# A change to a kernel

A Trainium2 kernel in raw Bass. Each change is traced through the code before it is run; then its result is given, and at the end why.

## The inputs

The reference program's inputs, by name, type and shape:

~~~text
L0_attn_x: float32 [4, 512, 128]
L0_attn_ln_g: float32 [128]
L0_attn_ln_b: float32 [128]
L0_attn_mh_g: float32 [8, 64]
L0_attn_mh_b: float32 [8, 64]
L0_attn_W_up_l: float32 [256, 128]
L0_attn_b_up_l: float32 [256]
L0_attn_W_up_r: float32 [512, 128]
L0_attn_b_up_r: float32 [512]
L0_attn_W_down: float32 [128, 512]
L0_attn_b_down: float32 [128]
L0_attn_conv_w: float32 [4]
L0_attn_conv_b: float32 []
L0_attn_W_skip: float32 [512, 256]
L0_attn_b_skip: float32 [512]
L0_attn_W_i: float32 [8, 256]
L0_attn_b_i: float32 [8]
L0_attn_W_f: float32 [8, 256]
L0_attn_b_f: float32 [8]
L0_attn_W_o: float32 [512, 256]
L0_attn_b_o: float32 [512]
L0_attn_W_q: float32 [512, 256]
L0_attn_b_q: float32 [512]
L0_attn_W_k: float32 [512, 256]
L0_attn_b_k: float32 [512]
L0_attn_W_v: float32 [512, 256]
L0_attn_b_v: float32 [512]
L0_ffn_w_router: float32 [128, 8]
L0_ffn_w1: float32 [8, 128, 512]
L0_ffn_b1: float32 [8, 512]
L0_ffn_w2: float32 [8, 512, 128]
L0_ffn_b2: float32 [8, 128]
~~~

## The kernel

This version passes the check below. Parts that the changes do not touch are left out, as marked.

~~~python
import math
from contextlib import ExitStack
import concourse.bass as bass
from concourse import mybir
F32 = mybir.dt.float32
F32R = mybir.dt.float32r
BF16 = mybir.dt.bfloat16
I32 = mybir.dt.int32
U32 = mybir.dt.uint32
ALU = mybir.AluOpType
ACT = mybir.ActivationFunctionType
AX_X = mybir.AxisListType.X
P = 128
D = 128
NT = 16
NB = 4
NC = 4
S = NC * P
NE = 8
# ... lines 20 to 23 left out
SLOT = D + 1
RING = 4
H = 8
HD = 64
HID = H * HD
# ... lines 29 to 35 stand in the diff
CAP = 15.0
NEG = -1.0e30
CONST = {}
_at = 0
for _n, _w in (("ident", 128), ("tri", 128), ("ones", 128), ("fill", 23), ("token", 16), ("rev", 8), ("thr", 16),
# ... lines 41 to 52 left out
class Steps:
    def __init__(self, eng, sem):
        self.eng, self.sem, self.base, self.n = eng, sem, 0, 0
# ... lines 56 to 58 left out
    def do(self, ins):
        self.did(ins)
        self.eng.wait_ge(self.sem, self.base + self.n)
    def settle(self):
        self.eng.wait_ge(self.sem, self.base + self.n)
    def loop(self, i, per):
        self.before = self.base + self.n
# ... lines 66 to 69 left out
def macaron(nc, x, consts, colpack, rowpack, w_router, w1, w2, b2, wul, wult, wurt, wqt, wkt, wskt, wvt, wot,
# ... lines 71 to 73 left out
    NFILL = -(-NSLOT // FROWS)
# ... lines 75 to 77 left out
    with ExitStack() as ctx:
        def sb(name, shape, dt=F32):
            return ctx.enter_context(nc.sbuf_tensor(name, shape, dt))
        def sem(name):
            return ctx.enter_context(nc.semaphore(name))
        bank = [ctx.enter_context(nc.psum_tensor(f"bank{i}", [P, 512], F32)) for i in range(8)]
        with ExitStack() as first:
            def whole(name, shape):
                return first.enter_context(nc.sbuf_tensor(name, shape, F32))
# ... lines 87 to 94 left out
        with ExitStack() as second:
            second.enter_context(nc.sbuf_tensor("BEFORE_XN1", [P, NE * FC * D + 4 * HID], F32))
            XN1 = second.enter_context(nc.sbuf_tensor("XN1", [P, NT, SLOT], F32))
# ... lines 98 to 104 left out
        X = sb("X", [P, NT, D])
# ... lines 106 to 108 left out
        W1 = sb("W1", [P, NE, W1C])
        B2 = sb("B2", [P, NE, D])
# ... lines 111 to 127 left out
        def const(name):
            a, w = CONST[name]
            return K[:, a:a + w]
# ... lines 131 to 138 left out
        XN = [XN0, XN1]
# ... lines 140 to 146 left out
        INCL = sb("INCL", [P, NE, NT])
        RK = sb("RK", [P, NT, NE])
# ... lines 149 to 152 left out
        EID, ROWNO = sb("EID", [P, 24], I32), sb("ROWNO", [P, 24], I32)
# ... lines 154 to 161 left out
        XBT = sb("XBT", [P, 2, P])
        W1R = sb("W1R", [P, 2, W1C])
# ... lines 164 to 214 left out
        OUT = sb("OUT", [P, HID])
        B2R = OUT[:, :].rearrange("p (j d) -> p j d", j=RING)
# ... lines 217 to 226 left out
        slots_filled = [sem(f"slots_filled_{f}") for f in range(2)]
        dve_step, pool_step = sem("dve_step"), sem("pool_step")
# ... lines 229 to 232 left out
        var_ready, rstd_ready, xn_ready = per_ffn("var_ready"), per_ffn("rstd_ready"), per_ffn("xn_ready")
# ... lines 234 to 236 left out
        ranks_full, pos_ready, scattered = per_ffn("ranks_full"), per_ffn("pos_ready"), per_ffn("scattered")
        scattered_early, roots_ready = sem("scattered_early"), sem("roots_ready")
        eid_ready, xb_loaded = per_ffn("eid_ready"), per_ffn_ring("xb_loaded")
        xbt_full, xbt_copied, w1_copied = per_ffn("xbt_full"), per_ffn("xbt_copied"), per_ffn("w1_copied")
# ... lines 241 to 251 left out
        pj_full, pj_free = sem("pj_full"), [sem(f"pj_free_{i}") for i in range(2)]
# ... lines 253 to 259 left out
        PJ = bank[0:2]
        TR, DM = bank[2], bank[3]
# ... lines 262 to 282 stand in the diff
            return dm_full, b * NDM + DM_USES.index(use) + 1
        def dm_read_at(b, use):
            return dm_free, b * NDM + DM_USES.index(use) + 2
        def tr_at(b, use):
            return b * NTR + TR_USES.index(use) + 1
        def tr_read_at(b, use):
            return tr_free, tr_at(b, use) + 1
# ... lines 290 to 298 stand in the diff
                for j in range(RING):
                    turn(RING * n + j, j, n)
            for j in range(NBLK % RING):
                turn(NBLK // RING * RING + j, j, NBLK // RING)
        GROUPS = [[(0, NT // 2), (NT // 2, NT)], [(0, NT - 4), (NT - 4, NT)]]
        TAIL = NBLK // RING * RING
        @block.sync
        def _(sp):
# ... lines 307 to 309 left out
            sp.dma_start(slots[0].rearrange("(p k) w -> p k w", p=P), FILL).then_inc(slots_filled[0], 16)
# ... lines 311 to 314 left out
            sp.dma_start(W1[:, :, :], w1).then_inc(ffn_loaded, 16)
            sp.dma_start(W2[:, :, :, :], w2).then_inc(ffn_loaded, 16)
            sp.dma_start(B2[:, :, :], b2.partition_broadcast(P)).then_inc(ffn_loaded, 16)
            for f in range(2):
                if f == 1:
                    for i in range(NFILL):
                        rows = slots[1][i * FROWS * P:(i + 1) * FROWS * P, :]
                        sp.dma_start(rows.rearrange("(p k) w -> p k w", p=P), FILL1[:, :, :]).then_inc(slots_filled[1], 16)
                    sp.wait_ge(*pj_full_at(NB - 1, "s3"))
# ... lines 324 to 330 left out
                def turn(k, j, n):
                    if isinstance(k, int) and k + RING >= NBLK:
                        return
                    sp.wait_ge(xbt_full[f], k + 1)
                    sp.wait_ge(idx_copied[f], k + 1)
                    if f == 1 and j == AHEAD - RING:
                        sp.wait_ge(eid_ready[f], 2)
                        sp.wait_ge(scattered[f], 16 * (NT - EARLY))
# ... lines 339 to 341 left out
                else:
                    sp.wait_ge(eid_ready[f], 1)
                first = [row_of(j) for j in range(RING)]
                if f == 1:
                    sp.wait_ge(scattered_early, 16 * EARLY)
# ... lines 347 to 353 left out
                for j in range(RING):
                    sp.wait_ge(y_sent[f][j], 16 * len(range(j, NBLK, RING)))
# ... lines 356 to 363 left out
        def _(pool):
            g = nc.gpsimd
            step = Steps(pool, pool_step)
# ... lines 367 to 376 left out
            step.settle()
            count(144, [[1, NC], [0, H]], 0, 0).then_inc(counted, 1)
            step.did(g.memset(FILL, 0.0))
            step.did(g.memset(FILL1[:, :, 0:D], 0.0))
            step.did(g.memset(FILL1[:, :, D:SLOT], 1.0e6))
            step.settle()
            def rstd(f, group):
# ... lines 384 to 391 stand in the diff
                                         in_=XN[f][:, t, :], in_offset=None).then_inc(done, 16)
            def ffn(f):
                if f == 0:
                    pool.wait_ge(first_loaded, 32)
                    g.tensor_copy(FILL[:, :, D], const("fill")).then_inc(fill_made, 1)
# ... lines 397 to 401 left out
                    pool.wait_ge(slots_filled[0], 16)
                    pool.wait_ge(pos_ready[0], 1)
                    pool.wait_ge(xn_ready[0], NT)
                    scatter(0, 0, NT, scattered[0])
                else:
                    pool.wait_ge(pos_ready[1], 2)
                    pool.wait_ge(xn_ready[1], NT)
# ... lines 409 to 419 left out
            def add_bdown(b):
                pool.wait_ge(u_ready, b + 1)
                g.tensor_tensor(UB[:, :, :], UB[:, :, :],
                                row("bdown", D).unsqueeze(1).to_broadcast([P, 4, D]), ALU.add).then_inc(ubd_ready, 1)
            def roots(b, c):
                pool.wait_ge(hvar_ready, b * NC + c + 1)
                g.tensor_tensor(HS[:, 3, :], HS[:, 2, :], MHALF[:, 0:H], ALU.pow).then_inc(roots_ready, 1)
            def head_norm(b, c):
# ... lines 428 to 432 left out
                step.do(g.tensor_tensor(H2[:, :, :], H2[:, :, :],
                                        row("mhg", HID).rearrange("p (h d) -> p h d", h=H), ALU.mult))
                pool.wait_ge(*pj_read_at(b, f"s{c}"))
                g.tensor_tensor(H2[:, :, :].rearrange("p h d -> p (h d)"), H2[:, :, :].rearrange("p h d -> p (h d)"),
                                SK[c], ALU.add).then_inc(hn_ready, 1)
            def sequence(b, last):
                if not last:
# ... lines 440 to 462 stand in the diff
            add_bdown(0)
            with pool.Fori(0, NB - 1) as b:
                step.loop(b, 3 * (NC - 1))
                sequence(b, False)
            step.looped(NB - 1)
            sequence(NB - 1, True)
            ffn(1)
        @block.scalar
        def _(act):
# ... lines 472 to 477 left out
            def xn_channels(f, q):
                if f == 0:
                    act.wait_ge(xt_full[f], q + 1)
                    done = xt_copied[f]
                elif q < 3:
                    act.wait_ge(*pj_full_at(NB - 1, f"xt{q}"))
                    done = pj_free[q % 2]
                else:
# ... lines 486 to 504 stand in the diff
                    for dst, src in ((WQT[:, :, :], wqt), (WKT[:, :, :], wkt), (WSKT[:, :, :], wskt),
                                     (WDT[:, :, :], wdt)):
                        act.dma_start(dst, src).then_inc(attn_loaded, 16)
                    act.wait_ge(consts_loaded, 16)
                    a.activation(IDB[:, :], ident, ACT.Copy)
                    a.activation(TRIB[:, :], const("tri"), ACT.Copy)
                    a.activation(ONESB[:, :], const("ones"), ACT.Copy)
                    a.activation(MASKB[:, :], const("mask"), ACT.Copy)
                    act.wait_ge(picks_ready, 1)
                    a.activation(SELQ[:, :, :].rearrange("p c (h s) -> p (c h) s", h=H),
                                 PICK[:, :, :].rearrange("p c h -> p (c h)").unsqueeze(2).to_broadcast([P, NC * H, P]),
                                 ACT.Copy).then_inc(constants_cast, 1)
                    act.wait_ge(fold_full, 2)
                    a.activation(WCH[:, :], bank[5][:, 0:256], ACT.Copy).then_inc(w_high, 1)
                    act.wait_ge(fold_full, 4)
# ... lines 520 to 528 stand in the diff
                        ins = a.activation(HT[:, j % 2, c, :], bank[2 + j % 2][:, c * P:(c + 1) * P], ACT.Relu,
                                           bias=W1R[:, j % 2, F + c:F + c + 1])
# ... lines 531 to 541 stand in the diff
                    exponentials(1)
            def head_in(b):
                act.wait_ge(*pj_full_at(b, "z"))
                a.activation(XTH[:, :], PJ[0][:, :], ACT.Copy).then_inc(xt_high, 1)
            def head_silu(b):
# ... lines 547 to 553 stand in the diff
                act.wait_ge(*pj_read_at(b, "x1"))
                a.activation(TH, YH, ACT.Tanh).then_inc(tanh_ready, 1)
            def round_xc(b):
                act.wait_ge(xc_ready, b + 2)
# ... lines 558 to 571 stand in the diff
                cols = DM[:, 0:2 * P].rearrange("p (i c r) -> p i c r", i=2, c=NC)
                per_chunk = DM[:, 2 * P:2 * P + 2 * NC * NP_].rearrange("p (i c m) -> p i c m", i=2, c=NC)
                a.activation(AC[:, :, :], cols[:, 0, :, 0:H], ACT.Copy)
                a.activation(EW[:, :, :], cols[:, 1, :, 0:H], ACT.Exp)
                a.activation(MINB[:, :, :], per_chunk[:, 1], ACT.Copy)
                a.activation(DEC[:, :, :], per_chunk[:, 0], ACT.Exp).then_inc(dm_free, 1)
# ... lines 578 to 584 stand in the diff
                elif what == "o":
                    a.activation(OT[:, c % 2, :], PJ[i][:, :], ACT.Tanh, scale=0.5).then_inc(pj_free[i], 1)
                elif what == "r":
                    a.activation(RTH[:, :], PJ[i][:, :], ACT.Tanh, scale=0.5).then_inc(rth_ready, 1)
                else:
                    a.activation(SK[c], PJ[i][:, :], ACT.Copy).then_inc(pj_free[i], 1)
            def decays(b, c, hf):
                n = b * NC + c
                act.wait_ge(pt_ready, 2 * n + 1)
                act.wait_ge(*dm_full_at(b, f"{('even', 'odd')[hf]}{c}"))
                for m in range(4):
                    h = 2 * m + hf
                    ins = a.activation(DT[:, hf, m, :], DM[:, m * P:(m + 1) * P], ACT.Exp, bias=AC[:, c, h:h + 1])
                ins.then_inc(dm_free, 1)
# ... lines 599 to 608 left out
            def out_t(b, c):
                act.wait_ge(*tr_full_at(b, f"o{c}"))
                a.activation(OUTT[:, :, :].rearrange("p m t -> p (m t)"), TR[:, :], ACT.Copy, scale=0.5)\
                    .then_inc(tr_free, 1)
            def chunk(b, c, last):
                nxt = (b, c + 1) if c < NC - 1 else None if last else (b + 1, 0)
                if c:
# ... lines 616 to 626 stand in the diff
                    take(*nxt, "o")
                state_decays(b, c)
                if c == NC - 1 and not last:
                    round_xc(b + 1)
                    head_gates(b + 1)
                if nxt:
# ... lines 633 to 643 stand in the diff
            def sequence(b, last):
                for c in range(NC):
# ... lines 646 to 662 left out
            def split_weights():
# ... lines 664 to 666 left out
                for high, weights, scale in ((WQH, WQT, 1.0), (WKH, WKT, HD ** -0.5), (WSKH, WSKT, 1.0)):
                    a.activation(high[:, :, :], weights[:, :, :], ACT.Copy, scale=scale).then_inc(w_high, 1)
# ... lines 669 to 687 left out
        def _(pe):
# ... lines 689 to 695 left out
            def xn_channels(f, q):
                if f == 0:
                    pe.wait_ge(x_loaded[q], 16)
# ... lines 699 to 705 stand in the diff
                    pe.wait_ge(xt_copied[f], q - 1)
                for j in range(4):
                    ins = t_.transpose(bank[q % 2][:, j * P:(j + 1) * P], X[:, 4 * q + j, :], ident)
                ins.then_inc(pj_full if f == 1 and q < 3 else xt_full[f], 1)
            def logits(f, q):
                if f == 0:
                    dst = bank[3]
                    pe.wait_ge(xt_copied[f], q + 1)
                    pe.wait_ge(router_ready, 1)
                else:
# ... lines 716 to 721 stand in the diff
            def early_logits(q):
                pe.wait_ge(*pj_read_at(NB - 1, f"xt{q}"))
                dst = pj_wait(NB - 1, "lg")
                for t in range(4 * q, 4 * q + 4):
                    ins = mm(dst[:, t * NE:(t + 1) * NE], XNT[:, q, t % 4 * P:(t % 4 + 1) * P], WRC[:, :])
                if q == 2:
                    ins.then_inc(pj_full, 1)
            def early_ranks():
                pe.wait_ge(onehot_ready[1], 1)
                pj_wait(NB - 1, "rk")
                oh = OH[:, 0:EARLY, :].rearrange("p t e -> p (t e)")
                n = EARLY * NE
                mm(EARLY_RANKS[:, 0:n], const("tri"), oh)
                mm(EARLY_RANKS[:, n:2 * n], const("ones"), oh).then_inc(pj_full, 1)
            def late_ranks():
                pe.wait_ge(onehot_ready[1], 2)
                pe.wait_ge(constants_cast, 1)
                n = NT - EARLY
                oh = OHB[:, :, :].rearrange("p t e -> p (t e)")
                mm(LATE_RANKS[:, 0:n * NE], TRIB[:, :], oh, True, False)
                for i in range(1, n):
                    mm(LATE_RANKS[:, i * NE:n * NE], ONESB[:, :], oh[:, 0:(n - i) * NE], False, i == n - 1)
                for i in range(n):
                    ins = mm(LATE_RANKS[:, n * NE:(n + 1) * NE], ONESB[:, :], oh[:, i * NE:(i + 1) * NE], i == 0, i == n - 1)
                ins.then_inc(ranks_full[1], 1)
            def ffn(f):
                if f == 0:
                    pe.wait_ge(first_loaded, 32)
                    mm(bank[3][:, 2 * P:2 * P + NE], const("ones"), WR[:, :]).then_inc(router_sum, 1)
                for q in range(3 * f, 4):
                    xn_channels(f, q)
# ... lines 753 to 761 stand in the diff
                    mm(bank[2][:, P:2 * P], const("ones"), oh).then_inc(ranks_full[f], 1)
# ... lines 763 to 765 left out
                    for j in range(2):
                        ins = mm(bank[4][:, j * D:(j + 1) * D], WULT[:, 3 + j * P:3 + (j + 1) * P], TZ[:, :])
# ... lines 768 to 771 left out
                    mm(bank[6][:, :], ident[0:1, :], row("br", HID)[0:1, :], False, True).then_inc(fold_full, 1)
                    pe.wait_ge(folds_ready, 3)
                    for i, w, bias in ((7, WVT, "bv"), (4, WOT, "bo")):
                        for j in range(2):
                            mm(bank[i][:, :], FOLD[:, j, :], w[:, j, :], j == 0, False)
                        mm(bank[i][:, :], ident[0:1, :], row(bias, HID)[0:1, :], False, True).then_inc(fold_full, 1)
# ... lines 778 to 786 left out
                pe.wait_ge(eid_ready[f], 1)
                def turn_x(k, j, n):
                    pe.wait_ge(xb_loaded[f][j], 16 * (n + 1))
                    t_.transpose(bank[j % 2][:, 0:P], XB[:, j, 0:D], ident).then_inc(xbt_full[f], 1)
                def up(k, j):
                    pe.wait_ge(xbt_copied[f], k + 1)
                    pe.wait_ge(w1_copied[f], k + 1)
# ... lines 794 to 798 left out
                def down(k, j, e):
# ... lines 800 to 803 left out
                    for c in range(FC):
                        ins = mm(bank[6 + j % 2][:, 0:D], HT[:, j % 2, c, :], W2[:, e, c, :], c == 0, c == FC - 1)
                    ins.then_inc(y_full[f], 1)
                def turn(k, j, n):
                    e = pe.value_load(EID[0:1, bass.ds(k, 1)], min_val=0, max_val=NE - 1)
                    if not (isinstance(k, int) and k + 2 >= NBLK):
                        turn_x(k + 2, (j + 2) % RING, n + (j + 2) // RING)
                    if not (isinstance(k, int) and k + 1 >= NBLK):
                        up(k + 1, (j + 1) % RING)
# ... lines 813 to 818 stand in the diff
                u = pj_uses(b).index(use)
                pe.wait_ge(pj_free[u % 2], b * (NPJ // 2) + u // 2 + 1)
                return PJ[u % 2]
            def dm_wait(b, use):
                pe.wait_ge(dm_free, b * NDM + DM_USES.index(use) + 1)
                return DM
            def tr_wait(b, use):
                pe.wait_ge(tr_free, tr_at(b, use))
# ... lines 827 to 833 left out
            def head_x(b):
                pe.wait_ge(*pj_read_at(b, "z"))
# ... lines 836 to 839 left out
            def head_gates(b):
                pe.wait_ge(xc_ready, b + 2)
                dst = pj_wait(b, "gates")
# ... lines 843 to 876 left out
            def project(b, c, what):
# ... lines 878 to 883 left out
                dst = pj_wait(b, f"{what}{c}")
# ... lines 885 to 889 left out
            def decays(b, c, hf):
                dm_wait(b, f"{('even', 'odd')[hf]}{c}")
                mm(DM[:, :], IDB[:, :], MASKB[:, :], True, False)
                for m in range(4):
                    h = 2 * m + hf
                    ins = mm(DM[:, m * P:(m + 1) * P], SELQ[:, c, h * P:(h + 1) * P], M3[:, :], False, m == 3)
                ins.then_inc(dm_full, 1)
# ... lines 897 to 901 left out
            def scores(b, c):
                if c == 0:
                    pe.wait_ge(*pj_read_at(b, "k2"))
                    pe.wait_ge(*pj_read_at(b, "k3"))
# ... lines 906 to 912 left out
            def from_state(b, c):
# ... lines 914 to 916 left out
                else:
                    pe.wait_ge(*tr_read_at(b, f"u{c - 1}"))
# ... lines 919 to 924 left out
            def to_state(b, c):
                pe.wait_ge(*pj_read_at(b, f"v{c}"))
                pe.wait_ge(*tr_read_at(b, f"k{c}"))
# ... lines 928 to 932 left out
            def values(b, c):
                pe.wait_ge(*pj_read_at(b, f"v{c}"))
# ... lines 935 to 951 left out
            def chunk(b, c, last):
                more = c < NC - 1
                nxt = (b, c + 1) if more else None if last else (b + 1, 0)
                if c:
                    decays(b, c, 0)
                    scores(b, c)
                else:
# ... lines 959 to 971 stand in the diff
                if nxt:
                    project(*nxt, "o")
                if more:
                    k_tokens(b, c + 1)
# ... lines 976 to 1001 stand in the diff
                head_columns(b)
                if between:
                    between()
                pe.wait_ge(m3_ready, b + 1)
                decays(b, 0, 0)
# ... lines 1007 to 1038 left out
        def _(dve):
            v = nc.vector
            step = Steps(dve, dve_step)
# ... lines 1042 to 1059 left out
            def layer_moments(f, group):
                lo, hi = GROUPS[f][group]
                for t in range(lo, hi):
                    if f == 0 and t % 4 == 0:
                        dve.wait_ge(x_loaded[t // 4], 16)
                    did(v.bn_stats(ST[:, t, :], X[:, t, :]))
                step.settle()
                moments(ST[:, lo:hi, :], LNA[:, :, lo:hi], D)
                v.tensor_scalar(LNA[:, 4, lo:hi], LNA[:, 3, lo:hi], 1e-5, None, ALU.add).then_inc(var_ready[f], 1)
# ... lines 1069 to 1072 left out
            def shift(f, group):
                lo, hi = GROUPS[f][group]
                dve.wait_ge(rstd_ready[f], group + 1)
# ... lines 1076 to 1108 left out
            def below_top(lo, hi, logits):
                return v.tensor_tensor(EX[:, lo:hi, :], logits, bc(RT[:, 0, lo:hi], [P, hi - lo, NE]), ALU.subtract)
            def scale_logits(f):
                v.tensor_tensor(EX[:, :, :], EX[:, :, :], bc(LNA[:, 5, :], [P, NT, NE]), ALU.mult).then_inc(shifted[f], 1)
            def early_choice():
# ... lines 1114 to 1120 stand in the diff
                did(v.tensor_scalar(CT[:, 0, :], const("rev"), -float(REGION * P), float(NE * REGION * P), ALU.mult, ALU.add))
                do(v.tensor_copy(TOTE[:, :, 0:EARLY], EARLY_RANKS[:, n:2 * n].rearrange("p (t e) -> p e t", e=NE)))
                do(v.tensor_tensor_scan(INCL[:, :, :].rearrange("p e t -> p (e t)"), const("reset16"),
                                        TOTE[:, :, :].rearrange("p e t -> p (e t)"), 0.0, ALU.mult, ALU.add))
                do(v.tensor_copy(CT[:, 1, :], INCL[:, :, EARLY - 1]))
            def early_route():
# ... lines 1127 to 1134 stand in the diff
            def early_blocks():
                do(v.tensor_tensor(CMP[:, :, :], bc(CT[:, 1, :], [P, NE, NT]),
                                   const("thr").unsqueeze(1).to_broadcast([P, NE, NT]), ALU.is_ge))
                do(v.tensor_reduce(CT[:, 2, :], CMP[:, :, :], AX_X, ALU.add))
                do(v.tensor_scalar(CT[:, 2, :], CT[:, 2, :], -1.0, None, ALU.add))
                do(v.tensor_tensor_scan(CT[:, 3, :], const("ones")[:, 0:NE], CT[:, 2, :], 0.0, ALU.mult, ALU.add))
                did(v.tensor_tensor(CT[:, 4, :], CT[:, 2, :], CT[:, 3, :], ALU.subtract))
                did(v.tensor_scalar(CT[:, 9, :], CT[:, 2, :], -1.0, float(REGION), ALU.mult, ALU.add))
                step.settle()
                do(v.tensor_scalar(CT[:, 4, :], CT[:, 4, :], float(AHEAD), 0.0, ALU.add, ALU.max))
                do(v.tensor_tensor(CT[:, 4, :], CT[:, 4, :], CT[:, 2, :], ALU.min))
                table(0, AHEAD, CT[:, 3, :])
                numbers(0, AHEAD)
            def numbers(at, n):
                did(v.tensor_scalar(ROWNO[:, at:at + n], ROWF[:, at:at + n], float(P), None, ALU.mult))
                do(v.tensor_scalar(EIDF[:, at:at + n], EIDF[:, at:at + n], float(NE - 1), None, ALU.min))
                v.tensor_copy(EID[:, at:at + n], EIDF[:, at:at + n]).then_inc(eid_ready[1], 1)
                dve.wait_ge(eid_ready[1], 2 if at else 1)
# ... lines 1153 to 1161 left out
            def late_route():
                n = NT - EARLY
                lgt = LATE_LOGITS[:, EARLY * NE:NT * NE].rearrange("p (t e) -> p t e", e=NE)
# ... lines 1165 to 1168 left out
                did(below_top(EARLY, NT, lgt))
                step.settle()
                dve.wait_ge(ranks_full[1], 1)
                do(v.tensor_tensor(RK[:, EARLY:NT, :], LATE_RANKS[:, 0:n * NE].rearrange("p (t e) -> p t e", e=NE),
                                   CT[:, 10, :].unsqueeze(1).to_broadcast([P, n, NE]), ALU.add))
                do(v.tensor_tensor(RK[:, EARLY:NT, :], RK[:, EARLY:NT, :], OHB[:, :, :], ALU.mult))
# ... lines 1175 to 1181 stand in the diff
                did(v.tensor_tensor(CT[:, 7, :], CT[:, 6, :], CT[:, 4, :], ALU.subtract))
                did(v.tensor_scalar(CT[:, 9, :], CT[:, 6, :], -1.0, float(REGION), ALU.mult, ALU.add))
# ... lines 1184 to 1189 stand in the diff
            def first_route():
                f = 0
                logits = bank[3][:, 0:NT * NE].rearrange("p (t e) -> p t e", e=NE)
# ... lines 1193 to 1211 left out
                v.tensor_copy(POS[:, :], RT[:, 4, :]).then_inc(pos_ready[f], 1)
# ... lines 1213 to 1219 left out
                v.tensor_copy(EID[:, :], EIDF[:, :]).then_inc(eid_ready[f], 1)
                dve.wait_ge(eid_ready[f], 1)
            def blocks(f):
                def copy_idx(k, j):
                    dve.wait_ge(xbt_full[f], k + 1)
                    if not (isinstance(k, int) and k < RING):
                        dve.wait_ge(y_sent[f][j], 4 * (k - j))
                    if f == 0:
                        v.tensor_copy(IDX[:, j:j + 1], XB[:, j, D:D + 1]).then_inc(idx_copied[f], 1)
# ... lines 1229 to 1232 left out
                def copy_w1(k, j):
                    e = dve.value_load(EID[0:1, bass.ds(k, 1)], min_val=0, max_val=NE - 1)
                    if not (isinstance(k, int) and k < 2):
                        dve.wait_ge(relu_act[f], k - 1)
                        dve.wait_ge(relu_dve[f], k - 1)
                    v.tensor_copy(B2R[:, j, :], B2[:, e, :])
                    v.tensor_copy(W1R[:, j % 2, :], W1[:, e, :]).then_inc(w1_copied[f], 1)
# ... lines 1240 to 1245 left out
                def add_b2(k, j):
                    dve.wait_ge(y_full[f], k + 1)
                    v.tensor_tensor(YB[:, j, :], bank[6 + j % 2][:, 0:D], B2R[:, j, :], ALU.add).then_inc(y_ready[f], 1)
                def turn(k, j, n):
                    def within(i):
                        return not (isinstance(k, int) and k + i >= NBLK)
                    if within(1):
                        relu(k + 1, (j + 1) % RING)
                        copy_idx(k + 1, (j + 1) % RING)
# ... lines 1255 to 1268 stand in the diff
                    scale_logits(1)
                    shares(1)
# ... lines 1271 to 1377 left out
            def scale_norm(b):
                dve.wait_ge(a_rstd, b + 1)
                v.tensor_tensor(ZB[:, :, 1:], UB[:, :, 1:], bc(LA[:, 7, :], [P, 4, D - 1]), ALU.mult).then_inc(z_ready, 1)
                dve.wait_ge(z_ready, b + 1)
                v.tensor_tensor(UB[:, :, :], UB[:, :, :], bc(LA[:, 6, :], [P, 4, D]), ALU.mult).then_inc(u_ready, 1)
# ... lines 1383 to 1396 left out
            def low_xt(b):
                dve.wait_ge(xt_high, b + 1)
                v.tensor_tensor(XTL[:, :], PJ[0][:, :], XTH[:, :].bitcast(F32), ALU.subtract).then_inc(pj_free[0], 1)
            def low_xc(b):
                dve.wait_ge(xc_high, b + 1)
                dve.wait_ge(*pj_full_at(b, "gates"))
# ... lines 1403 to 1410 left out
            def gate_scans(b):
                dve.wait_ge(*pj_read_at(b, "gates"))
# ... lines 1413 to 1440 left out
            def take_k(b, c):
                if c == 0:
                    dve.wait_ge(*dm_read_at(b, "columns"))
                dve.wait_ge(*tr_full_at(b, f"k{c}"))
                v.tensor_tensor(KW[:, c % 2, :, :], TR[:, :].rearrange("p (h d) -> p h d", h=H),
# ... lines 1446 to 1452 stand in the diff
                n = b * NC + c
                dve.wait_ge(st_full, 2 * n + hf + 1)
                dve.wait_ge(*dm_read_at(b, f"{('even', 'odd')[hf]}{c}"))
                v.tensor_tensor(PT[:, hf, :, :].rearrange("p m t -> p (m t)"), SB[hf][:, :],
                                DT[:, hf, :, :].rearrange("p m t -> p (m t)"), ALU.mult).then_inc(pt_ready, 1)
# ... lines 1458 to 1461 left out
            def new_state(b, c):
# ... lines 1463 to 1468 left out
                dve.wait_ge(*tr_read_at(b, f"u{c}"))
            def centre(b, c):
# ... lines 1471 to 1483 left out
                dve.wait_ge(*pj_read_at(b, f"o{c}"))
# ... lines 1485 to 1495 left out
            def norm_products(b, c):
                dve.wait_ge(roots_ready, b + c - 2 if c == 3 and not (isinstance(b, int) and b == NB - 1) else b + c - 1)
# ... lines 1498 to 1500 left out
                dve.wait_ge(*pj_read_at(b, f"s{c}"))
                v.tensor_tensor(flat, flat, SK[c], ALU.add).then_inc(hn_ready, 1)
            def gate(b, c):
                dve.wait_ge(hn_ready, b * NC + c + 2)
                dve.wait_ge(*pj_read_at(b, f"r{c}"))
# ... lines 1506 to 1509 left out
            def update_x(b, c):
                dve.wait_ge(*tr_full_at(b, f"d{c}"))
                t = X[:, bass.ds(b * 4 + c, 1), :].rearrange("p a d -> p (a d)")
# ... lines 1513 to 1518 stand in the diff
                    take_k(b, 0)
                if c >= 2:
# ... lines 1521 to 1532 stand in the diff
                    gate_scans(b + 1)
                    take_r(b + 1, 0)
# ... lines 1535 to 1543 stand in the diff
                    scale_norm(b + 1)
                if more:
# ... lines 1546 to 1553 left out
            def sequence(b, last):
                for c in range(NC):
                    chunk(b, c, last)
# ... lines 1557 to 1577 stand in the diff
            reset_state()
# ... lines 1579 to 1591 left out
            dve.wait_ge(*tr_read_at(NB - 1, "d3"))
# ... lines 1593 to 1615 left out
def kernel(**inputs):
# ... lines 1617 to 1635 left out
    gates = np.zeros((P, 2, 40), np.float32)
# ... lines 1637 to 1655 left out
~~~

## The check

Each version is built for the chip and then run in the instruction-level simulator with its race detector on. The run must end, and the outputs must be finite and agree with the reference within bounds. A version can fail by a data race, a semaphore race, a deadlock, NaN or inf, wrong values, a read of memory that it has not written, or a refusal by the build. The simulator fills memory that was never written with NaN and refuses most reads of bytes that still belong to an earlier tile.

## Change 1, to the kernel above

~~~diff
--- before.py
+++ after.py
@@ -29,7 +29,7 @@
 NP_ = H // 2
 EARLY = NT - 4
 AHEAD = 5
-AMID = 7
+AMID, AMORE = 4, 9
 REGION = NT
 NSLOT = NE * REGION + NBLK - AHEAD
 FROWS = 4
@@ -262,21 +262,21 @@
         SB = bank[4:6]
         NB_ = bank[6:8]
         EARLY_LOGITS, EARLY_RANKS = PJ[1], PJ[0]
-        LATE_LOGITS, LATE_RANKS = bank[6], bank[7]
+        LATE_LOGITS, LATE_RANKS = PJ[0][:, 2 * P:3 * P], PJ[0][:, 3 * P:4 * P]
         PJ_USES = ["z", "x0", "x1", "v0", "o0", "gates", "r0", "q0", "q1", "q2", "q3", "k0", "k1", "k2", "k3", "s0",
                    *(f"{what}{c}" for c in range(1, NC) for what in "vors")]
         NPJ = len(PJ_USES)
-        LAST_USES = [*PJ_USES, "xt0", "xt1", "xt2", "lg", "rk"]
+        LAST_USES = [*PJ_USES[:16], "xt0", "xt1", "xt2", "lg", *PJ_USES[16:20], "rk", *PJ_USES[20:]]
         def pj_uses(b):
             return LAST_USES if isinstance(b, int) and b == NB - 1 else PJ_USES
         TR_USES = ["k0", "k1", "u0", "k2", "u1", "o0", "d0", "k3", "u2", "o1", "d1", "o2", "d2", "o3", "d3"]
         NTR = len(TR_USES)
-        def pj_bank(use):
-            return LAST_USES.index(use) % 2
+        def pj_bank(b, use):
+            return pj_uses(b).index(use) % 2
         def pj_full_at(b, use):
             return pj_full, b * NPJ + pj_uses(b).index(use) + 1
         def pj_read_at(b, use):
-            return pj_free[pj_bank(use)], b * (NPJ // 2) + pj_uses(b).index(use) // 2 + 2
+            return pj_free[pj_bank(b, use)], b * (NPJ // 2) + pj_uses(b).index(use) // 2 + 2
         DM_USES = ["carry", "columns", *(f"{what}{c}" for c in range(NC) for what in ("even", "odd", "state"))]
         NDM = len(DM_USES)
         def dm_full_at(b, use):
@@ -290,9 +290,11 @@
         def tr_full_at(b, use):
             return tr_full, tr_at(b, use)
         block = ctx.enter_context(nc.Block())
-        def over_blocks(eng, turn, between=None):
+        def over_blocks(eng, turn, between=None, after=()):
             for j in range(RING):
                 turn(j, j, 0)
+                if j < len(after):
+                    after[j]()
             if between:
                 between()
             with eng.Fori(1, NBLK // RING) as n:
@@ -384,8 +386,8 @@
                 lo, hi = GROUPS[f][group]
                 pool.wait_ge(var_ready[f], group + 1)
                 g.tensor_tensor(LNA[:, 5, lo:hi], LNA[:, 4, lo:hi], MHALF[:, lo:hi], ALU.pow).then_inc(rstd_ready[f], 1)
-            def token_numbers(f):
-                step.do(g.tensor_copy(XN[f][:, :, D], const("token")))
+            def token_numbers(f, lo=0, hi=NT):
+                step.do(g.tensor_copy(XN[f][:, lo:hi, D], const("token")[:, lo:hi]))
             def scatter(f, lo, hi, done):
                 for t in range(lo, hi):
                     g.indirect_dma_start(out=slots[f], out_offset=bass.IndirectOffsetOnAxis(ap=POS[:, t:t + 1], axis=0),
@@ -440,23 +442,28 @@
                     norms(b + 1)
                 else:
                     rstd(1, 0)
+                    pool.wait_ge(*pj_full_at(b, "k3"))
+                    token_numbers(1, 0, EARLY)
                 head_norm(b, 0)
+                if last:
+                    pool.wait_ge(slots_filled[1], 16 * NFILL)
+                    pool.wait_ge(pos_ready[1], 1)
+                    pool.wait_ge(xn_ready[1], AMID)
+                    scatter(1, 0, AMID, scattered_early)
                 head_norm(b, 1)
                 if not last:
                     add_bdown(b + 1)
                     head_norm(b, 2)
                     roots(b, 3)
                     return
+                pool.wait_ge(xn_ready[1], EARLY)
+                scatter(1, AMID, AMORE, scattered_early)
+                roots(b, 2)
+                scatter(1, AMORE, EARLY, scattered_early)
                 pool.wait_ge(*pj_full_at(b, "s3"))
-                token_numbers(1)
-                roots(b, 2)
+                token_numbers(1, EARLY, NT)
                 roots(b, 3)
-                pool.wait_ge(slots_filled[1], 16 * NFILL)
-                pool.wait_ge(pos_ready[1], 1)
-                pool.wait_ge(xn_ready[1], EARLY)
-                scatter(1, 0, AMID, scattered_early)
                 rstd(1, 1)
-                scatter(1, AMID, EARLY, scattered_early)
             ffn(0)
             pool.wait_ge(cols_loaded, 48)
             norms(0)
@@ -486,19 +493,33 @@
                     act.wait_ge(xt_full[f], 1)
                     done = xt_copied[f]
                 a.activation(XNT[:, q, :], bank[q % 2][:, :], ACT.Copy).then_inc(done, 1)
-            def layer_norm(f, group):
+            def layer_norm(f, group, tiles=None):
                 act.wait_ge(shift_ready[f], group + 1)
-                for t in range(*GROUPS[f][group]):
+                for t in range(*(tiles or GROUPS[f][group])):
                     a.activation(XN[f][:, t, 0:D], X[:, t, :], ACT.Identity, scale=LNA[:, 5, t:t + 1],
                                  bias=LNA[:, 6, t:t + 1]).then_inc(xn_ready[f], 1)
+            def first_weights():
+                act.wait_ge(eid_ready[1], 1)
+                for k in range(2):
+                    e = act.value_load(EID[0:1, k:k + 1], min_val=0, max_val=NE - 1)
+                    a.activation(B2R[:, k, :], B2[:, e, :], ACT.Copy)
+                    a.activation(W1R[:, k, :], W1[:, e, :], ACT.Copy).then_inc(w1_copied[1], 1)
+            def x_block(f, k, j):
+                act.wait_ge(xbt_full[f], k + 1)
+                a.activation(XBT[:, j % 2, :], bank[j % 2][:, 0:P], ACT.Copy).then_inc(xbt_copied[f], 1)
             def exponentials(f):
                 act.wait_ge(shifted[f], 1)
                 a.activation(EX[:, :, :], EX[:, :, :], ACT.Exp).then_inc(exp_ready[f], 1)
             def ffn(f):
+                if f == 1:
+                    first_weights()
                 for q in range(3 * f, 4):
                     xn_channels(f, q)
                 if f == 0:
                     layer_norm(0, 0)
+                else:
+                    x_block(1, 0, 0)
+                    x_block(1, 1, 1)
                 layer_norm(f, 1)
                 if f == 0:
                     exponentials(0)
@@ -520,9 +541,6 @@
                     act.wait_ge(skip_bias_ready, 1)
                     for high, i in ((WURH, 6), (WVH, 7), (WOH, 4)):
                         a.activation(high[:, :], bank[i][:, :], ACT.Copy).then_inc(w_high, 1)
-                def x_block(k, j):
-                    act.wait_ge(xbt_full[f], k + 1)
-                    a.activation(XBT[:, j % 2, :], bank[j % 2][:, 0:P], ACT.Copy).then_inc(xbt_copied[f], 1)
                 def relu(k, j):
                     act.wait_ge(h_full[f], 2 * k + 1)
                     for c in range(2):
@@ -531,11 +549,12 @@
                     ins.then_inc(relu_act[f], 1)
                 def turn(k, j, n):
                     if not (isinstance(k, int) and k + 2 >= NBLK):
-                        x_block(k + 2, (j + 2) % RING)
+                        x_block(f, k + 2, (j + 2) % RING)
                     if not (isinstance(k, int) and k + 1 >= NBLK):
                         relu(k + 1, (j + 1) % RING)
-                x_block(0, 0)
-                x_block(1, 1)
+                if f == 0:
+                    x_block(0, 0, 0)
+                    x_block(0, 1, 1)
                 relu(0, 0)
                 over_blocks(act, turn)
                 if f == 1:
@@ -547,7 +566,7 @@
                 act.wait_ge(xc_ready, b + 1)
                 for j in range(2):
                     act.wait_ge(*pj_full_at(b, f"x{j}"))
-                    i = pj_bank(f"x{j}")
+                    i = pj_bank(b, f"x{j}")
                     a.activation(YH[:, j, :], PJ[i][:, :], ACT.Identity, scale=0.5, bias=HBX[:, j:j + 1])\
                      .then_inc(pj_free[i], 1)
                 act.wait_ge(*pj_read_at(b, "x0"))
@@ -558,14 +577,14 @@
                 a.activation(XCH[:, :, :], XC[:, :, :], ACT.Copy).then_inc(xc_high, 1)
             def head_gates(b):
                 act.wait_ge(*pj_full_at(b, "gates"))
-                i = pj_bank("gates")
+                i = pj_bank(b, "gates")
                 a.activation(TIF[:, 1, :], PJ[i][:, P:2 * P], ACT.Tanh, scale=1.0 / CAP, bias=BIF[:, 1:2])
                 a.activation(TIF[:, 0, :], PJ[i][:, 0:P], ACT.Tanh, scale=1.0 / CAP, bias=BIF[:, 0:1])\
                  .then_inc(pj_free[i], 1)
             def head_qk(b, m):
                 use = f"q{m}" if m < 4 else f"k{m - 4}"
                 act.wait_ge(*pj_full_at(b, use))
-                i = pj_bank(use)
+                i = pj_bank(b, use)
                 a.activation(QKT[:, m, :], PJ[i][:, :], ACT.Identity, bias=col("bq", m)).then_inc(pj_free[i], 1)
             def head_columns(b):
                 act.wait_ge(*dm_full_at(b, "columns"))
@@ -578,7 +597,7 @@
                 act.wait_ge(*dm_read_at(b, "columns"))
             def take(b, c, what):
                 act.wait_ge(*pj_full_at(b, f"{what}{c}"))
-                i = pj_bank(f"{what}{c}")
+                i = pj_bank(b, f"{what}{c}")
                 if what == "v":
                     a.activation(VX[:, c % 2, :, 0:HD], PJ[i][:, :].rearrange("p (h d) -> p h d", h=H), ACT.Copy)\
                         .then_inc(pj_free[i], 1)
@@ -616,11 +635,15 @@
                     decays(b, c, 0)
                 if c >= 2:
                     out_t(b, c - 2)
-                if last and c == 3:
+                if last and c == 0:
+                    xn_channels(1, 0)
+                    xn_channels(1, 1)
+                    decays(b, 0, 1)
                     xn_channels(1, 2)
                 if nxt:
                     take(*nxt, "v")
-                decays(b, c, 1)
+                if not (last and c == 0):
+                    decays(b, c, 1)
                 if c:
                     squares(b, c - 1)
                 if nxt:
@@ -633,11 +656,8 @@
                     take(*nxt, "r")
                 if c < NC - 1:
                     take(*nxt, "s")
-                elif last:
-                    layer_norm(1, 0)
-                if last and c == 2:
-                    xn_channels(1, 0)
-                    xn_channels(1, 1)
+                if last and c < 2:
+                    layer_norm(1, 0, (c * EARLY // 2, (c + 1) * EARLY // 2))
                 if c == 2 and not last:
                     head_in(b + 1)
                     head_silu(b + 1)
@@ -699,7 +719,7 @@
                 else:
                     pe.wait_ge(*tr_read_at(q, "d3"))
                 if f == 1 and q == 3:
-                    pe.wait_ge(*pj_read_at(NB - 1, "lg"))
+                    pe.wait_ge(*pj_read_at(NB - 1, "r3"))
                 elif f == 1:
                     pj_wait(NB - 1, f"xt{q}")
                 elif q >= 2:
@@ -716,6 +736,7 @@
                     dst = LATE_LOGITS
                     pe.wait_ge(xt_copied[f], 1)
                     pe.wait_ge(hv_read, NB * NC + 1)
+                    pe.wait_ge(*pj_read_at(NB - 1, "s3"))
                 for t in range(4 * q, 4 * q + 4):
                     ins = mm(dst[:, t * NE:(t + 1) * NE], XNT[:, q, t % 4 * P:(t % 4 + 1) * P], WRC[:, :])
                 ins.then_inc(logits_full[f], 1)
@@ -753,9 +774,7 @@
                     if q > 3 * f:
                         logits(f, q - 1)
                 logits(f, 3)
-                if f == 1:
-                    late_ranks()
-                else:
+                if f == 0:
                     pe.wait_ge(onehot_ready[f], 1)
                     oh = OH[:, :, :].rearrange("p t e -> p (t e)")
                     mm(bank[2][:, 0:P], const("tri"), oh)
@@ -813,6 +832,8 @@
                     down(k, j, e)
                 turn_x(0, 0, 0)
                 turn_x(1, 1, 0)
+                if f == 1:
+                    late_ranks()
                 up(0, 0)
                 over_blocks(pe, turn, lambda: pe.wait_ge(eid_ready[f], 1 + f))
             def pj_wait(b, use):
@@ -959,13 +980,18 @@
                     k_tokens(b, 0)
                 if c >= 2:
                     transpose_out(b, c - 2)
-                if last and c == 3:
+                if last and c == 0:
+                    xn_channels(1, 0)
+                    xn_channels(1, 1)
+                    decays(b, 0, 1)
                     xn_channels(1, 2)
+                    for q in range(3):
+                        early_logits(q)
                 if nxt:
                     project(*nxt, "v")
-                decays(b, c, 1)
+                if not (last and c == 0):
+                    decays(b, c, 1)
                 if last and c == 3:
-                    early_logits(0)
                     state_decays(b, c)
                 if c >= 2:
                     down_out(b, c - 2)
@@ -976,26 +1002,20 @@
                 elif not last:
                     state_decays(b, c)
                     head_gates(b + 1)
-                if last and c == 3:
-                    early_logits(1)
-                    early_logits(2)
-                elif more:
+                if more:
                     state_decays(b, c)
                 if nxt:
                     project(*nxt, "r")
                 if more:
                     project(b, c + 1, "s")
+                if last and c == 0:
+                    early_ranks()
                 if c == 2 and not last:
                     head_z(b + 1)
                 from_state(b, c)
                 if more:
                     to_state(b, c)
                 values(b, c)
-                if last and c == 2:
-                    xn_channels(1, 0)
-                    xn_channels(1, 1)
-                if last and c == 3:
-                    early_ranks()
                 if c == 2 and not last:
                     head_x(b + 1)
             def open_sequence(b, between=None):
@@ -1114,7 +1134,7 @@
                 lgt = EARLY_LOGITS[:, 0:EARLY * NE].rearrange("p (t e) -> p t e", e=NE)
                 dve.wait_ge(*pj_full_at(NB - 1, "lg"))
                 choose(1, 0, EARLY, lgt, OH[:, 0:EARLY, :])
-                below_top(0, EARLY, lgt).then_inc(pj_free[pj_bank("lg")], 1)
+                below_top(0, EARLY, lgt).then_inc(pj_free[pj_bank(NB - 1, "lg")], 1)
             def early_firsts():
                 n = EARLY * NE
                 dve.wait_ge(*pj_full_at(NB - 1, "rk"))
@@ -1127,8 +1147,10 @@
                 n = EARLY * NE
                 do(v.tensor_tensor(INCL[:, :, :], INCL[:, :, :], TOTE[:, :, :], ALU.subtract))
                 do(v.tensor_tensor(INCL[:, :, :], INCL[:, :, :], bc(CT[:, 0, :], [P, NE, NT]), ALU.add))
-                do(v.tensor_tensor(RK[:, 0:EARLY, :], EARLY_RANKS[:, 0:n].rearrange("p (t e) -> p t e", e=NE),
-                                   INCL[:, :, 0:EARLY].rearrange("p e t -> p t e"), ALU.add))
+                v.tensor_tensor(RK[:, 0:EARLY, :], EARLY_RANKS[:, 0:n].rearrange("p (t e) -> p t e", e=NE),
+                                INCL[:, :, 0:EARLY].rearrange("p e t -> p t e"), ALU.add)\
+                    .then_inc(pj_free[pj_bank(NB - 1, "rk")], 1)
+                dve.wait_ge(*pj_read_at(NB - 1, "rk"))
                 do(v.tensor_tensor(RK[:, 0:EARLY, :], RK[:, 0:EARLY, :], OH[:, 0:EARLY, :], ALU.mult))
                 do(v.tensor_reduce(RT[:, 4, 0:EARLY], RK[:, 0:EARLY, :], AX_X, ALU.add))
                 v.tensor_copy(POS[:, 0:EARLY], RT[:, 4, 0:EARLY]).then_inc(pos_ready[1], 1)
@@ -1175,7 +1197,7 @@
                 do(v.tensor_reduce(RT[:, 4, EARLY:NT], RK[:, EARLY:NT, :], AX_X, ALU.add))
                 v.tensor_copy(POS[:, EARLY:NT], RT[:, 4, EARLY:NT]).then_inc(pos_ready[1], 1)
                 do(v.tensor_tensor(CT[:, 5, :], LATE_RANKS[:, n * NE:(n + 1) * NE], CT[:, 1, :], ALU.add))
-            def late_blocks():
+            def late_counts():
                 do(v.tensor_tensor(CMP[:, :, :], bc(CT[:, 5, :], [P, NE, NT]),
                                    const("thr").unsqueeze(1).to_broadcast([P, NE, NT]), ALU.is_gt))
                 do(v.tensor_reduce(CT[:, 6, :], CMP[:, :, :], AX_X, ALU.add))
@@ -1184,6 +1206,7 @@
                 step.settle()
                 did(v.tensor_tensor(CT[:, 9, 0:NE - 1], CT[:, 9, 0:NE - 1], CT[:, 4, 1:NE], ALU.add))
                 do(v.tensor_tensor_scan(CT[:, 8, :], const("ones")[:, 0:NE], CT[:, 7, :], 0.0, ALU.mult, ALU.add))
+            def late_blocks():
                 table(AHEAD, NBLK - AHEAD, CT[:, 8, :])
                 do(v.tensor_scalar(ROWF[:, AHEAD:NBLK], ROWF[:, AHEAD:NBLK], CT[:, 4, 0:1], None, ALU.add))
                 numbers(AHEAD, NBLK - AHEAD)
@@ -1255,14 +1278,13 @@
                     if within(3):
                         copy_w1(k + 3, (j + 3) % RING)
                     add_b2(k, j)
-                copy_w1(0, 0)
-                copy_w1(1, 1)
-                if f == 1:
-                    late_blocks()
+                if f == 0:
+                    copy_w1(0, 0)
+                    copy_w1(1, 1)
                 copy_idx(0, 0)
                 relu(0, 0)
                 copy_w1(2, 2)
-                over_blocks(dve, turn)
+                over_blocks(dve, turn, after=(late_counts, late_blocks) if f == 1 else ())
                 if f == 0:
                     low_weights()
                 else:
@@ -1446,7 +1468,7 @@
                                 bc(EW[:, c, :], [P, H, HD]), ALU.mult).then_inc(tr_free, 1)
             def take_r(b, c):
                 dve.wait_ge(rth_ready, b * NC + c + 1)
-                i = pj_bank(f"r{c}")
+                i = pj_bank(b, f"r{c}")
                 v.scalar_tensor_tensor(out=GR[c], in0=RTH[:, :], scalar=1.0, in1=PJ[i][:, :],
                                        op0=ALU.add, op1=ALU.mult).then_inc(pj_free[i], 1)
             def weigh(b, c, hf):
@@ -1513,6 +1535,9 @@
                 v.tensor_tensor(t, t, TR[:, 0:D], ALU.add).then_inc(tr_free, 1)
             def chunk(b, c, last):
                 more = c < NC - 1
+                if last and c == 0:
+                    dve.wait_ge(*tr_read_at(NB - 2, "d3"))
+                    layer_moments(1, 0)
                 if c:
                     weigh(b, c, 0)
                 else:
@@ -1521,12 +1546,16 @@
                     update_x(b, c - 2)
                 if c:
                     variance(b, c - 1)
-                if more:
-                    take_k(b, c + 1)
-                weigh(b, c, 1)
+                if last and c == 0:
+                    weigh(b, 0, 1)
+                    early_choice()
+                    take_k(b, 1)
+                else:
+                    if more:
+                        take_k(b, c + 1)
+                    weigh(b, c, 1)
                 scale_q(b, c)
                 if last and c == 3:
-                    early_choice()
                     norm_products(b, 2)
                 if c == 3 and not last:
                     low_xc(b + 1)
@@ -1535,9 +1564,11 @@
                 if more:
                     take_r(b, c + 1)
                 if last and c == 0:
-                    layer_moments(1, 0)
-                if last and c == 2:
                     shift(1, 0)
+                    early_firsts()
+                    early_route()
+                if last and c == 1:
+                    early_blocks()
                 if c == 0 and not last:
                     norm_moments(b + 1)
                 if c == 1 and not last:
@@ -1557,21 +1588,15 @@
                 if not last:
                     reset_state()
                     gate_rows(b + 1)
-                if last:
-                    early_firsts()
                 variance(b, 3)
                 if not last:
                     gate_copies(b + 1)
-                if last:
-                    early_route()
                 update_x(b, 2)
                 norm_products(b, 3)
                 gate(b, 3)
                 if not last:
                     add_u(b + 1)
                     weigh(b + 1, 0, 0)
-                else:
-                    early_blocks()
                 update_x(b, 3)
             ffn(0)
             add_u(0)
~~~

### Trace

**1. Hunks in order.**
- AMID becomes 4 and AMORE 9 (scatter split points). LATE_LOGITS and LATE_RANKS move to PJ[0] columns 256:384 and 384:512.
- LAST_USES is reordered and `pj_bank` takes b. `over_blocks` gains `after`.
- Pool: `token_numbers` takes a range, and the last sequence's scatters move earlier.
- ACT: ranged `layer_norm`; `first_weights` writes B2R and W1R; `x_block` is hoisted; `xn_channels` moves to chunk 0; `layer_norm` goes to chunks 0 and 1.
- PE: transposes, early logits and early ranks move to chunk 0. Waits on r3 and s3 are added, and `late_ranks` follows two `turn_x`.
- DVE: moments, choice, firsts and route go to chunk 0, early blocks to chunk 1. rk gains a release. `late_counts` and `late_blocks` follow turns 0 and 1.

**2. Do the PJ positions match PE issue order?** LAST_USES indices: k3=14, s0=15, xt0=16, xt1=17, xt2=18, lg=19, v1=20, o1=21, r1=22, s1=23, rk=24, v2=25, o2=26, r2=27, s2=28, v3=29, o3=30, r3=31, s3=32. PE chunk(3,0) issues xt0, xt1, the odd decays (DM), xt2, lg, v1, o1, r1, s1, rk. This is the same order. `early_logits` increments pj_full only at q==2, so lg counts once.

**3. Do the banks match the code that names them?** xt0, xt1, xt2 give parity 0, 1, 0, equal to `bank[q % 2]`. lg is odd and EARLY_LOGITS is PJ[1]. rk is even and EARLY_RANKS is PJ[0]. v2 is now in bank 1, and `take` reads `PJ[i]` with `pj_bank(b, ...)`. With a register b, or b+1, PJ_USES is used. The only uses of sequence 3 named that way are among the first 16, where both lists agree.

**4. Counts.** `pj_wait(3,"xt0")` needs pj_free[0] >= 42+8+1 = 51: one initial increment, 42 from three sequences, 8 from indices 0..14. The rk read wait is 42+12+2 = 56: 1+42+13, the thirteenth being the new `.then_inc(pj_free[pj_bank(NB - 1, "rk")], 1)`. o2 (index 26) needs 42+13+1 = 56, so without that release it would stall; it is present. s3 full is 84+33 = 117, the final total.

**5. Is there a cycle in chunk(3,0)?** PE xt1 needs s0 read by ACT in the opening. ACT runs xt0, xt1, `decays(b, 0, 1)`, xt2, then v1; PE has the same order. DVE runs moments, `weigh(b, 0, 1)`, then `early_choice`. The weigh needs ACT's odd decays, which precede xt2. lg then needs only ACT copies. o1 in bank 1 waits for DVE's `below_top`, and `take_k(b, 1)` comes after it, so DVE does not wait on k1 before releasing lg. rk waits for r1 in bank 0, freed by `take_r(b, 1)`, which precedes `early_firsts`. No cycle.

**6. Can Pool block the others?** `rstd(1, 0)` waits var_ready[1], raised by moments at DVE's chunk start. DVE `shift` and ACT `layer_norm` 0..5 follow. After `head_norm(b, 0)` Pool waits pos_ready (DVE chunk 0) and xn_ready 4 (ACT chunk 0 yields 6). After `head_norm(b, 1)` it waits 12, yielded by ACT chunk 1. Then `roots(b,2)` brings roots_ready to 4, equal to b+c-1 = 4 for `norm_products(3,2)`, and `roots(b,3)` brings 5. `rstd(1,1)` comes last but before `ffn(1)`, and DVE has no Pool need that precedes its second var_ready except those roots.

**7. Are X tiles 0..11 final when read early?** They belong to sequences 0..2. PE waits `tr_read_at(q, "d3")`, for q=2 the value 30+15+1 = 46, raised by `update_x(2,3)`. DVE waits the same before `layer_moments`. Later updates touch tiles 12..15.

**8. XN1's overlay.** XN1's storage is given back when `second` closes, so early writes could hit attention weights. Tiles 0..11 are 12*129*4 = 6192 bytes of 8256. Pool waits k3 full before their token column; ACT has passed `head_qk` for k3 before normalising. Tiles 12..15 wait for s3. This split fits Q/K weights lying under the first tiles, but the allocations between are left out, so the layout itself is not settled by printed lines. Likewise any aliases of XNT, OH or the table scratch stay unseen.

**9. ACT's first_weights.** B2R is OUT. Is OUT still wanted? PE transposes it for o3, and only ACT's `out_t` drains that, in `sequence(NB-1, True)`, before `ffn(1)`; the placement of `out_t(b,3)` is left out, but d3 requires it. EID 0 and 1 are covered by eid_ready[1] >= 1, from `numbers(0, AHEAD)`. The W1R copy carries w1_copied, with the B2R copy ahead of it in ACT's strict FIFO. `value_load` and a fp32 SBUF-to-SBUF Copy are legal on ACT.

**10. Two engines increment w1_copied[1]. Can up(1)'s wait for 2 pass on a DVE increment?** DVE's first is `copy_w1(2,2)`, behind relu_act[1] >= 1. ACT's relu(0) follows both of its own copies. Hence the DVE increment is always the third, and no wait is ambiguous.

**11. Late phase order.** ACT waits for `x_block` 0 and 1 before `layer_norm(1,1)`. Those need the early scatters only: 12*16 = 192. PE does `turn_x` 0 and 1, then `late_ranks` on onehot_ready 2, which needs logits(1,3), already issued. Late `pos_ready` follows. ACT then normalises the late tiles and Pool scatters. No edge returns from late scatter to block 0 or 1.

**12. Delayed tables.** DVE turn 0 copies weights for 3, `late_counts` runs, turn 1 copies for 4, then `late_blocks` writes columns 5 onward. Turn 2 first needs column 5. SP's first late load is turn(1), guarded by eid_ready 2. DVE turn 1 needs y_full 2, which blocks 0..3 satisfy without block 5. PE's loop starts at k=4 after its wait for 2.

**13. PJ[0] shared late.** Logits reach columns 352:384, ranks 384:424; the `turn_x` transpose takes 0:128. Logits wait for s3 read, the last user of bank 0; xt3 waits for r3 read, the last of bank 1. A transpose clears the bank's has_written bits, but the `late_ranks` groups run without interruption, and the second group starts after the first ended. Values are safe.

**14. Does the bank itself collide?** DVE's late choice may read bank 0 while `turn_x(0)` writes other columns, with no semaphore between. The Trainium skill's PSUM page calls that a collision on the chip, per bank and quadrant. The passing blocks have ACT's `relu` wait h_full 2k+1 and read half of a bank; if its other half is announced by the next increment, simultaneous bank use by disjoint columns would already be present. Step 13's byte ranges are disjoint. How the detector weighs banks is not printed; this remains the main danger.

**15. Weighing.** Semaphore totals, bank parity and engine orders agree, and no cycle or overlapping byte access was found. The riskiest new access is the late logits and ranks in bank 0 beside the block transposes; `pe.wait_ge(*pj_read_at(NB - 1, "s3"))` and the column split close it for bytes. Hidden overlays leave a smaller doubt. The forecast is that this version will pass, with a race as the likeliest alternative.

Verdict before the run: it passes the check (chance of passing: 70 in 100).

### Result

The version failed with a data race.

~~~text
PsumBankConflict: PSUM bank conflict (core 0): DVE READ(bank0) and the earlier PE WRITE(bank0) both use PSUM bank 0, partitions 0-31, and nothing orders them: the earlier instruction is PE instruction #1754 and engine DVE is only synchronized with PE instructions through #1753.
Prior Instruction I-3390 :  PE Matmult wait:S[xb_loaded_1_0]>=16 out=[dt.float32@bank0_set:[[512, 128], [1, 128]]] in=[dt.float32@K_set:[[1111, 128], [1, 128]], dt.float32@XB_set:[[516, 128], [1, 128]]] start_tensor_calc=True stop_tensor_calc=True is_transpose=True tile_size=(128, 128) tile_position=(0, 0)  update:S[xbt_full_1]++1
Current Instruction I-5521 : DVE TensorReduce wait:S[logits_full_1]>=1 out=[dt.float32@RT_set+12:[[128, 128], [1, 4]]] in=[dt.float32@bank0_set+352:[[512, 128], [8, 4], [1, 8]]] op=AluOpType.max axis=AxisListType.X  update:S[dve_step]++1
~~~

## Trying a fix

Step 14 found it: PE #1754 is `turn_x(0)`, I-5521 the late choice's max at `bank0_set+352`, and DVE is synchronized only through #1753. Moving `LATE_LOGITS` and `LATE_RANKS` set it off; banks 6 and 7 separate all late reads from block transposes and each other.

~~~diff
--- before.py
+++ after.py
@@ -263,5 +263,5 @@
         NB_ = bank[6:8]
         EARLY_LOGITS, EARLY_RANKS = PJ[1], PJ[0]
-        LATE_LOGITS, LATE_RANKS = PJ[0][:, 2 * P:3 * P], PJ[0][:, 3 * P:4 * P]
+        LATE_LOGITS, LATE_RANKS = bank[6], bank[7]
         PJ_USES = ["z", "x0", "x1", "v0", "o0", "gates", "r0", "q0", "q1", "q2", "q3", "k0", "k1", "k2", "k3", "s0",
                    *(f"{what}{c}" for c in range(1, NC) for what in "vors")]
~~~

Late logits keep their `hv_read` wait for bank 6, and late ranks follow DVE's second `onehot_ready` before using bank 7. The first `down` into either bank follows a DVE `relu` issued after `late_route`. The retained s3 wait still frees bank 0 for `turn_x(0)`. No semaphore total changes. The delayed `late_counts` and `late_blocks`, or a left-out alias, could hide a second fault; passing remains likelier. Chance of passing: 77 in 100.

The patched version passed the check.

The run confirms that separate banks end the conflict; the patched version was not run on a chip. This cures the fault, giving up the late results' place in `PJ[0]`. The s3 wait still stands in `logits`, whose bank 6 no longer needs it; it could stand before `turn_x(0, 0, 0)`. The forecast's order of `down` after `late_route` rests partly on left-out lines.

## Why change 1 failed

The Trainium skill's PSUM page gives the deciding rule: a TensorE write and a VectorE read collide per bank and quadrant, whatever the columns. If they overlap on a chip, that page gives `PSUM_COLLISION` and mostly wrong data in the colliding read, so a run on a chip could give wrong results. Before the change the same block transposes used bank 0 while the late logits lay in bank 6, so no wait between the two was needed.

The trace in hindsight. Step 14 cited the rule for the right pair, then set it aside because ACT's `relu` waits `2 * k + 1` and reads part of a bank. That analogy proves nothing: the matmuls of `up` that raise `h_full` are not printed, and one possibly shared bank would not order this pair. How the detector weighs banks was indeed not printed, but the rule was reason enough to demand an ordering.

Step 13's "Values are safe" judged by byte ranges and has_written bits, not by who uses the bank at the same time. Step 15 said only that the wait and the column split close the access "for bytes", which is true but does not order the bank, and it still forecast a pass. Step 6 also ended too widely: besides the roots, DVE waits for Pool in `shift` on `rstd_ready` and in `gate` on `hn_ready`; this played no part in the failure.

The same placement carried likely further conflicts (not run): ACT's `x_block(1, 0, 0)` reads bank 0 waiting only on `xbt_full`, and `late_ranks` writes it while `below_top` may still read logits. The patched version has neither, since logits, ranks and transposes lie in different banks. The counts 51, 56, 46 and 117 recount correctly.

To carry over. When a change moves a PSUM result into another bank, list every access to that bank that could run beside the result's write or its reads, later writes by the engine that made the result included. For each pair on different engines that shares a quadrant, demand that semaphores order it, directly or through a chain; disjoint columns do not separate them.
